# A change to a kernel

A Trainium2 kernel in raw Bass. Each change is traced through the code before it is run; then its result is given, and at the end why.

## The inputs

From the reference program:

~~~python
kernel_name = 'mk_sandwich_d1_jaxref_r8_ccd3b9'
~~~

The reference program's inputs, by name, type and shape:

~~~text
L0_attn_x: float32 [2, 1024, 128]
L0_attn_Wqkv: float32 [384, 128]
L0_attn_Wproj: float32 [128, 128]
L0_attn_bproj: float32 [128]
L0_ffn_Wqkv: float32 [6, 128, 3072]
L0_ffn_q_scale: float32 [6, 64]
L0_ffn_k_scale: float32 [6, 64]
L0_ffn_Wo: float32 [6, 1024, 128]
L0_ffn_ln_g: float32 [6, 128]
L0_ffn_ln_b: float32 [6, 128]
L0_ffn_W1: float32 [6, 128, 682]
L0_ffn_b1: float32 [6, 682]
L0_ffn_W2: float32 [6, 341, 128]
L0_ffn_b2: float32 [6, 128]
~~~

## The kernel

This version passes the check below. Parts that the changes do not touch are left out, as marked.

~~~python
from contextlib import ExitStack
import concourse.bass as bass
from concourse import mybir
F32 = mybir.dt.float32
BF16 = mybir.dt.bfloat16
I32 = mybir.dt.int32
ALU = mybir.AluOpType
ACT = mybir.ActivationFunctionType
AX = mybir.AxisListType
P = 128
B, N, D = 2, 1024, 128
T = B * N
GT = 512
NG = T // GT
NT = T // P
EPS = 1e-5
H1, D1 = 16, 8
QT = N // P
DEPTH, HEADS, DH, WIN = 6, 16, 64, 32
INNER = HEADS * DH
NC = INNER // P
F = 341
# ... lines 23 to 36 left out
SIDE_RING = 3
# ... lines 38 to 40 left out
        for kind, g in side_steps(s):
# ... lines 42 to 49 left out
SIDE_KINDS = ("xT", "mean0", "var0", "oT", "proj", "mean1", "var1", "mean2", "var2")
def first_attention(nc, c, x, wqkv, wproj, bproj, weights):
    with ExitStack() as ctx:
        sb = lambda n, s, d=F32: ctx.enter_context(nc.sbuf_tensor(n, s, d))
        sem = lambda n: ctx.enter_context(nc.semaphore(n))
        side = ctx.enter_context(nc.psum_tensor("side_ps", [P, SIDE_RING, GT], F32))
# ... lines 56 to 61 left out
        qkv = sb("qkv", [P, 4, 3, D1, H1])
        qk_prod = sb("qk_prod", [P, 2, D1, H1, H1])
        pv_prod = sb("pv_prod", [P, 2, H1, D1, H1])
        prob = sb("prob", [P, 2, H1, H1])
        nmax, den = sb("nmax", [P, 2, H1]), sb("den", [P, 2, H1])
        o_tok = sb("o_tok", [P, 2, TPG, D])
        x_loaded, w_loaded, const_loaded = sem("x_loaded"), sem("w_loaded"), sem("p_const_loaded")
        cleared, cast_ready, wT_filled, wT_ready = sem("p_cleared"), sem("cast_ready"), sem("wT_filled"), sem("wT_ready")
        filled = {kind: sem(f"p_{kind}_filled") for kind in SIDE_KINDS}
        drained = [sem(f"side{s}_drained") for s in range(SIDE_RING)]
        sq_ready, log_ready = sem("p_sq_ready"), sem("p_log_ready")
# ... lines 73 to 81 left out
        def slot(kind, g):
            return SIDE_PLACE[kind, g] % SIDE_RING
        def read(kind, g):
            return drained[slot(kind, g)], SIDE_PLACE[kind, g] // SIDE_RING + 1
        def unit(kind, g):
            return side[:, slot(kind, g), :]
        def norm_index(r, g):
            return norms.index((f"mean{r}", g))
        def cols(g):
            return slice(g * GT, (g + 1) * GT)
# ... lines 92 to 103 left out
        with nc.Block() as block:
            @block.sync
            def _(sp):
                for h in range(4):
                    sp.dma_start(xin[:, 4 * h:4 * h + 4, :], x_rows[:, 4 * h:4 * h + 4, :]).then_inc(x_loaded, 16)
# ... lines 109 to 114 stand in the diff
                weights.load_wo(sp, 0)
                weights.load_ffn(sp, 0)
# ... lines 117 to 123 stand in the diff
                pool.wait_ge(cleared, 1)
                nc.gpsimd.memset(c.eps[:], EPS).then_inc(cleared, 1)
                pool.wait_ge(cleared, 2)
                nc.gpsimd.memset(c.xsA[:], 0.0).then_inc(cleared, 1)
                pool.wait_ge(cleared, 3)
                def scale0(g):
                    pool.wait_ge(*read("var0", g))
                    if g >= 2:
                        pool.wait_ge(qkv_filled, TPG * (g - 1))
                    nc.gpsimd.tensor_tensor(xn[:, g % 2, :], xc[:, norm_index(0, g) % 3, :], sd[:, norm_index(0, g) % 3, :],
                                            ALU.mult).then_inc(xn_ready, 1)
# ... lines 135 to 174 left out
            def _(act):
# ... lines 176 to 244 left out
            def _(dve):
# ... lines 246 to 271 left out
                def values(t):
# ... lines 273 to 280 left out
                    nc.vector.tensor_reduce(den[:, t % 2, :], prob[:, t % 2, :, :], AX.X, ALU.add).then_inc(den_ready, 1)
                    dve.wait_ge(den_ready, t + 1)
                    nc.vector.reciprocal(den[:, t % 2, :], den[:, t % 2, :]).then_inc(rec_ready, 1)
                def outputs(t):
# ... lines 285 to 288 left out
                    nc.vector.tensor_reduce(num(t), pv_prod[:, t % 2, :, :, :], AX.X, ALU.add).then_inc(num_ready, 1)
                    dve.wait_ge(num_ready, t + 1)
                    dve.wait_ge(rec_ready, t + 1)
                    if t >= 2 * TPG:
                        dve.wait_ge(filled["oT"], t // TPG - 1)
                    nc.vector.tensor_tensor(o_tok[:, t // TPG % 2, t % TPG, :].rearrange("p (h d) -> p h d", h=H1), num(t),
                                            den[:, t % 2, :, None].broadcast_to([P, H1, D1]), ALU.mult).then_inc(o_ready, 1)
# ... lines 296 to 301 stand in the diff
                        scores(s)
                    if 0 <= s - 1 < NT:
                        soft(s - 1)
                    if 0 <= s - 2 < NT:
                        outputs(s - 2)
                    if 0 <= s - 1 < NT:
                        values(s - 1)
# ... lines 309 to 315 stand in the diff
                    k = SIDE_PLACE[kind, g]
                    if k >= SIDE_RING:
                        pe.wait_ge(drained[k % SIDE_RING], k // SIDE_RING)
                def project(t):
# ... lines 320 to 324 left out
                def mean(r, g):
                    if r == 0:
                        pe.wait_ge(*read("xT", g))
                    elif r == 1:
                        pe.wait_ge(*read("proj", g))
# ... lines 330 to 354 left out
                for s in range(STEPS):
# ... lines 356 to 369 left out
                    for kind, g in side_steps(s):
# ... lines 371 to 374 left out
                        elif kind == "oT":
# ... lines 376 to 379 left out
                            m.then_inc(filled["oT"], 1)
                        elif kind == "proj":
                            pe.wait_ge(*read("oT", g))
                            free("proj", g)
                            nc.tensor.matmul(unit("proj", g), wpT[:], oT[:, g % 2, :], start=True, stop=True).then_inc(filled["proj"], 1)
def shift_copy(nc, src, dst, g):
    col = xcol(g * GT)
# ... lines 387 to 417 stand in the diff
        eng.dma_start(self.w1[:], w1[layer]).then_inc(loaded, 16)
        for part in range(2):
            for i, (off, sz) in enumerate(FCH):
                src = b1[layer, part * F + off:part * F + off + sz].rearrange("(p q) -> p q", q=1)
                eng.dma_start(self.b1[0:sz, part, i:i + 1], src).then_inc(loaded, 16)
        for i, (off, sz) in enumerate(FCH):
            eng.dma_start(self.w2[0:sz, i, :], w2[layer, off:off + sz, :]).then_inc(loaded, 16)
LT = NT
# ... lines 426 to 438 stand in the diff
def pe_order():
    order = []
    for i in range(LAST):
        for kind in STEP:
            n = group_at(i, kind) if kind in ("W", "mean", "var", "h", "y") else tile_at(i, kind)
            if n is not None:
# ... lines 445 to 451 stand in the diff
        s = min(range(RING), key=lambda r: (free[r], r))
        where[kind, n] = (s, used[s])
# ... lines 454 to 460 stand in the diff
        sem = lambda n: ctx.enter_context(nc.semaphore(n))
# ... lines 462 to 469 stand in the diff
        nm, rs = sb("nmax_l", [P, 2, 2, NC]), sb("rsum", [P, 2, NC, 2])
        pT = sb("pT", [P, NC, P])
        oT = sb("oT_grp", [P, NC, GT])
# ... lines 473 to 484 stand in the diff
        xsF_ready, fsq_ready, fln_ready, rsd_ready, norm_ready, xn_ready, gelu_ready, xsA_ready = (sem(n) for n in (
            "xsF_ready", "f_sq_ready", "f_ln_ready", "f_rsd_ready", "f_norm_ready", "f_xn_ready", "gelu_ready", "xsA_ready"))
        def slot(kind, n):
            return WHERE[kind, n][0]
        def read(kind, n):
            return drained[slot(kind, n)], WHERE[kind, n][1] + 1
        def unit(kind, n):
            return ring[:, slot(kind, n), :]
        def tile_col(n):
# ... lines 494 to 499 stand in the diff
            @block.sync
            def _(sp):
                def move(n, dst, w, src, half, of):
                    sp.dma_start(vw[dst, n % 2, w, :, :], v[src, of % 2, half, :, :]).then_inc(windows_ready[n % 2], 16)
                def build_windows(n):
                    sp.wait_ge(*read("v", n))
                    if n >= 2:
                        sp.wait_ge(filled["O"], n - 1)
                    if n == 0:
                        sp.wait_ge(v_cleared, 1)
                    for half in range(2):
                        lo = 64 * half
                        move(n, slice(lo, lo + WIN), 0, slice(P - WIN, P), half, n + 1)
# ... lines 513 to 523 stand in the diff
                    if t == 2 and layer:
                        sp.wait_ge(filled["W"], layer * NG)
                        wt.load_wo(sp, layer)
                    if t == 5 and layer:
                        sp.wait_ge(*read("y", layer * NG - 1))
                        wt.load_ffn(sp, layer)
            @block.gpsimd
            def _(pool):
                def tables(layer):
# ... lines 533 to 560 stand in the diff
                nc.gpsimd.memset(v[P - WIN:, 1, :, :, :], 0.0).then_inc(v_cleared, 1)
                pool.wait_ge(v_cleared, 1)
                def each(body, n):
# ... lines 564 to 574 stand in the diff
            def _(act):
                def evacuate(kind, n, out, in_=None):
                    act.wait_ge(filled[kind], n + 1)
                    nc.scalar.activation(out, unit(kind, n) if in_ is None else in_, ACT.Copy).then_inc(drained[slot(kind, n)], 1)
# ... lines 579 to 598 stand in the diff
                        act.wait_ge(filled["S"], n)
                    else:
                        act.wait_ge(kT_cleared, 1)
                    act.wait_ge(filled["kT"], n + 1)
                    nc.scalar.activation(kT[:, :, n % 2, WIN:], src, ACT.Copy)
                    lead = src[:, :, P - WIN:] if (n + 1) % QT else c.xsA[:, None, 0:XPAD].broadcast_to([P, NC, WIN])
                    nc.scalar.activation(kT[:, :, (n + 1) % 2, 0:WIN], lead, ACT.Copy).then_inc(drained[slot("kT", n)], 1)
                def values(n):
                    if n >= 2:
                        act.wait_ge(filled["O"], n - 1)
                    if n >= 1:
# ... lines 610 to 616 stand in the diff
                        act.wait_ge(filled["O"], n)
                    evacuate("PT", n, pT[:].rearrange("p c t -> p (c t)"))
                def out_columns(n):
                    if n % TPG == 0 and n:
                        act.wait_ge(filled["W"], n // TPG)
                    evacuate("O", n, oT[:, :, (n % TPG) * P:(n % TPG + 1) * P],
                             unit("O", n).rearrange("p (c t) -> p c t", c=NC))
                def ffn_square(g):
                    act.wait_ge(*read("mean", g))
                    nc.scalar.activation(sd[:], xn[:], ACT.Square).then_inc(fsq_ready, 1)
                def ffn_rstd(g):
                    act.wait_ge(filled["var"], g + 1)
                    nc.scalar.activation(sd[:], unit("var", g)[:, 0:GT], ACT.Ln, bias=c.eps[:, 0:1]).then_inc(fln_ready, 1)
                    act.wait_ge(fln_ready, g + 1)
                    nc.scalar.activation(sd[:], sd[:], ACT.Exp, scale=-0.5).then_inc(drained[slot("var", g)], 1)
                def gelu(ch, g):
                    m, sz = g * len(FCH) + ch, FCH[ch][1]
                    act.wait_ge(filled[f"h{ch}"], g + 1)
                    act.wait_ge(wt.ffn_loaded, (g // NG + 1) * wt.FFN)
                    if m >= 2:
                        act.wait_ge(*read(f"h{(m - 2) % len(FCH)}", (m - 2) // len(FCH)))
                    nc.scalar.activation(gl[0:sz, m % 2, :], unit(f"h{ch}", g)[0:sz, 0:GT], ACT.Gelu,
                                         bias=wt.b1[0:sz, 1, ch:ch + 1]).then_inc(gelu_ready, 1)
# ... lines 640 to 643 left out
                def each(body, n):
                    if n is not None:
                        body(n)
                nc.scalar.preload_act_table_set("natural_log_exp_and_others")
                for i in range(LAST):
# ... lines 649 to 691 stand in the diff
                    dve.wait_ge(nm_ready, n + 1)
                    if n >= 2:
                        dve.wait_ge(filled["PT"], n - 1)
                        dve.wait_ge(rs_ready, n - 1)
                    nc.vector.tensor_tensor(prob[:, n % 2].rearrange("p c r k -> p r c k"), by_rc(unit("S", n)),
                                            nm[:, n % 2, :, :, None].broadcast_to([P, 2, NC, 2 * WIN]), ALU.add).then_inc(drained[slot("S", n)], 1)
                def sums(n):
# ... lines 699 to 701 left out
                    nc.vector.tensor_reduce(rs[:, n % 2], prob[:, n % 2], AX.X, ALU.add).then_inc(rs_ready, 1)
                    dve.wait_ge(rs_ready, n + 1)
                    nc.vector.reciprocal(rs[:, n % 2], rs[:, n % 2]).then_inc(rr_ready, 1)
                def add_attention(g):
                    cols = slice((g % NG) * GT, (g % NG + 1) * GT)
                    dve.wait_ge(filled["W"], g + 1)
                    nc.vector.tensor_tensor(c.xT[:, cols], unit("W", g)[:, 0:GT], c.xT[:, cols], ALU.add).then_inc(drained[slot("W", g)], 1)
# ... lines 709 to 715 left out
                    nc.vector.tensor_tensor(xn[:], c.xsF[:, col:col + GT], unit("mean", g)[:, 0:GT],
                                            ALU.subtract).then_inc(drained[slot("mean", g)], 1)
# ... lines 718 to 723 left out
                def gate(ch, g):
# ... lines 725 to 728 left out
                    nc.vector.scalar_tensor_tensor(hh[0:sz, ch, :], unit(f"h{ch}", g)[0:sz, GT:], wt.b1[0:sz, 0, ch:ch + 1],
                                                   gl[0:sz, m % 2, :], ALU.add, ALU.mult).then_inc(drained[slot(f"h{ch}", g)], 1)
                def add_ffn(g):
                    cols = slice((g % NG) * GT, (g % NG + 1) * GT)
                    dve.wait_ge(filled["y"], g + 1)
                    nc.vector.scalar_tensor_tensor(c.xT[:, cols], unit("y", g)[:, 0:GT], wt.b2[:, 0:1], c.xT[:, cols],
                                                   ALU.add, ALU.add).then_inc(drained[slot("y", g)], 1)
                    dve.wait_ge(*read("y", g))
                    if g < GROUPS - NG:
                        shift_copy(nc, c.xT, c.xsA, g % NG).then_inc(xsA_ready, 1)
                def gates(g):
                    for ch in range(len(FCH)):
                        gate(ch, g)
                def each(body, n):
# ... lines 743 to 753 stand in the diff
                    each(soft, tile_at(i, "S"))
                    each(gates, group_at(i, "h"))
            @block.tensor
            def _(pe):
                def window(n, j, r):
                    half = slice(64 * r, 64 * r + 64)
                    if j % 2 == 0:
                        return vw[half, n % 2, j // 2, :, :]
                    return v[half, n % 2, r, :, :] if j == 1 + 2 * r else vw[half, n % 2, 2, :, :]
                for kind, n in ORDER:
                    s, uses = WHERE[kind, n]
                    if uses:
# ... lines 766 to 780 stand in the diff
                            pe.wait_ge(wt.v_loaded[layer % 2], (layer // 2 + 1) * wt.V)
                        wv = wt.qkv[:, layer % 2, 2 * INNER:].rearrange("p (c r d) -> p r c d", r=2, c=NC)
# ... lines 783 to 793 stand in the diff
                            rows = first_tile if j == 0 else 0
                            for r in range(2):
                                half = slice(64 * r, 64 * r + 64)
# ... lines 797 to 803 stand in the diff
                                for j in range(WPT):
                                    m = nc.tensor.matmul(
                                        ps[32 * j:32 * j + 32, r * GT + ch * 64:r * GT + ch * 64 + 64],
                                        qT[64 * r:64 * r + 64, ch, 32 * j:32 * j + 32],
                                        kT[64 * r:64 * r + 64, ch, n % 2, 32 * j:32 * j + 64],
                                        start=False, stop=(ch == NC - 1), skip_group_check=True)
# ... lines 810 to 813 left out
                    elif kind == "O":
                        for part in ("PT", "v"):
                            pe.wait_ge(*read(part, n))
# ... lines 817 to 848 left out
def finish(nc, c, out):
    with ExitStack() as ctx:
        sb = lambda n, s, d=F32: ctx.enter_context(nc.sbuf_tensor(n, s, d))
        sem = lambda n: ctx.enter_context(nc.semaphore(n))
        ps = ctx.enter_context(nc.psum_tensor("fin_ps", [P, 8, GT], F32))
        xc, sd, z, rows = (sb(n, [P, T]) for n in ("e_xc", "e_sd", "e_z", "e_rows"))
        mean_filled, xc_ready, sq_ready, var_filled, log_ready, sd_ready = (sem(f"e_{n}") for n in (
            "mean_filled", "xc", "sq", "var_filled", "log", "sd"))
        y_ready, z_ready, zT_filled, rows_ready, stored = (sem(n) for n in ("y_ready", "z_ready", "zT_filled", "rows_ready", "out_stored"))
        with nc.Block() as block:
            @block.sync
            def _(sp):
# ... lines 861 to 866 left out
            def _(pe):
# ... lines 868 to 883 left out
            def _(act):
# ... lines 885 to 905 left out
            def _(pool):
                for g in range(NG):
                    pool.wait_ge(sd_ready, g + 1)
                    nc.gpsimd.tensor_tensor(grp(z)(g), grp(xc)(g), grp(sd)(g), ALU.mult).then_inc(y_ready, 1)
            @block.vector
            def _(dve):
                for g in range(NG):
                    dve.wait_ge(mean_filled, g + 1)
                    nc.vector.tensor_tensor(grp(xc)(g), grp(c.xT)(g), ps[:, g, :], ALU.subtract).then_inc(xc_ready, 1)
                for g in range(NG):
# ... lines 916 to 935 stand in the diff
def constants():
    import numpy as np
    f = np.float32
    half = np.arange(0, DH, 2, dtype=f)
    inv = (f(1.0) / np.power(f(10000.0), half / f(DH))).astype(f)
    t = np.arange(N, dtype=f)
    ang = (t[:, None] * inv[None, :]).astype(f)
    base = ((half + f(0.4 * DH)) / f(1.4 * DH)).astype(f)
    power = ((t - f(N // 2)) / f(WIN // 2)).astype(f)
# ... lines 945 to 957 stand in the diff
    import numpy as _np
    import concourse.bacc as _bacc
    from concourse import mybir as _mybir
# ... lines 961 to 968 stand in the diff
    args.append(nc.dram_tensor("out", (B, N, D), _mybir.dt.float32, kind="ExternalOutput").ap())
    program(nc, *args)
    r = _run(nc, [arrays], core_ids=[0])
    return r.results[0]["out"]
~~~

## The check

Each version is built for the chip and then run in the instruction-level simulator with its race detector on. The run must end, and the outputs must be finite and agree with the reference within bounds. A version can fail by a data race, a semaphore race, a deadlock, NaN or inf, wrong values, a read of memory that it has not written, or a refusal by the build. The simulator fills memory that was never written with NaN and refuses most reads of bytes that still belong to an earlier tile.

## Change 1, to the kernel above

~~~diff
--- before.py
+++ after.py
@@ -109,6 +109,8 @@
                 sp.dma_start(wp_in[:], wproj).then_inc(w_loaded, 16)
                 sp.dma_start(bp[:], bproj.rearrange("(p o) -> p o", o=1)).then_inc(w_loaded, 16)
                 sp.dma_start(c.rope[:], c.rope_dram).then_inc(const_loaded, 16)
+                sp.dma_start(c.ropeT[:], c.ropeT_dram).then_inc(const_loaded, 16)
+                sp.dma_start(c.qs[:], c.qs_dram).then_inc(const_loaded, 16)
                 weights.load_scales(sp, 0)
                 for part in range(3):
                     weights.load_qkv(sp, 0, part)
@@ -117,7 +119,7 @@
                 weights.load_scales(sp, 1)
                 for part in range(3):
                     weights.load_qkv(sp, 1, part)
-                sp.wait_ge(const_loaded, 16)
+                sp.wait_ge(const_loaded, 48)
             @block.gpsimd
             def _(pool):
                 nc.gpsimd.memset(c.ones_d[:], 1.0 / D).then_inc(cleared, 1)
@@ -296,6 +298,7 @@
                 dve.wait_ge(w_loaded, 80)
                 nc.vector.tensor_copy(c.identb[:], c.ident[:]).then_inc(cast_ready, 1)
                 nc.vector.tensor_copy(c.mask[:], c.mask32[:]).then_inc(cast_ready, 1)
+                nc.vector.tensor_reduce(c.quarters[:], c.ident[:].rearrange("p (h d) -> p h d", h=4), AX.X, ALU.add).then_inc(cast_ready, 1)
                 centre(0, 0)
                 for s in range(STEPS):
                     if s < NT:
@@ -309,7 +312,7 @@
                     for kind, g in side_steps(s):
                         if kind[:4] == "mean":
                             centre(int(kind[4]), g)
-                dve.wait_ge(cast_ready, 2)
+                dve.wait_ge(cast_ready, 3)
             @block.tensor
             def _(pe):
                 def free(kind, g):
@@ -387,31 +390,30 @@
     nc.vector.tensor_copy(dst[0:64, col:col + GT], src[0:64, g * GT:(g + 1) * GT])
     return nc.vector.tensor_copy(dst[64:P, col + 1:col + 1 + GT], src[64:P, g * GT:(g + 1) * GT])
 class Weights:
-    SCALES, QK, V, WO, FFN = 32, 32, 16, 64, 16 * 13
-    def __init__(self, nc, ctx, wqkv, qs, ks, wo, lg, lb, w1, b1, w2, b2):
+    SCALES, QK, V, WO, FFN = 16, 32, 16, 64, 16 * 13
+    def __init__(self, nc, ctx, wqkv, ks, wo, lg, lb, w1, b1, w2, b2):
         sb = lambda n, s, d=F32: ctx.enter_context(nc.sbuf_tensor(n, s, d))
-        self.dram = (wqkv, qs, ks, wo, lg, lb, w1, b1, w2, b2)
+        self.dram = (wqkv, ks, wo, lg, lb, w1, b1, w2, b2)
         self.qkv, self.wo = sb("w_qkv", [P, 2, 3 * INNER]), sb("w_o", [P, NC, D])
-        self.scales = sb("qk_scales", [P, 2, 2, DH])
+        self.scales = sb("k_scales", [P, 2, DH])
         self.lg, self.lb, self.b2 = sb("ln_g", [P, 1]), sb("ln_b", [P, 1]), sb("b2", [P, 1])
         self.w1, self.b1, self.w2 = sb("w1", [P, 2 * F]), sb("b1", [P, 2, len(FCH)]), sb("w2", [P, len(FCH), D])
         self.scales_loaded, self.qk_loaded, self.v_loaded = (
             [ctx.enter_context(nc.semaphore(f"{n}{b}")) for b in range(2)] for n in ("w_scales_loaded", "w_qk_loaded", "w_v_loaded"))
         self.wo_loaded, self.ffn_loaded = (ctx.enter_context(nc.semaphore(n)) for n in ("w_o_loaded", "w_ffn_loaded"))
     def load_scales(self, eng, layer):
-        for i, t in enumerate(self.dram[1:3]):
-            eng.dma_start(self.scales[:, layer % 2, i, :], t[layer:layer + 1, :].broadcast_to([P, DH])).then_inc(self.scales_loaded[layer % 2], 16)
+        eng.dma_start(self.scales[:, layer % 2, :], self.dram[1][layer:layer + 1, :].broadcast_to([P, DH])).then_inc(self.scales_loaded[layer % 2], 16)
     def load_qkv(self, eng, layer, part):
         cols = slice(part * INNER, (part + 1) * INNER)
         loaded = (self.v_loaded if part == 2 else self.qk_loaded)[layer % 2]
         eng.dma_start(self.qkv[:, layer % 2, cols], self.dram[0][layer, :, cols]).then_inc(loaded, 16)
     def load_wo(self, eng, layer):
-        src = self.dram[3][layer].rearrange("(m a r d) o -> a r d m o", a=2, r=2, d=DH)
+        src = self.dram[2][layer].rearrange("(m a r d) o -> a r d m o", a=2, r=2, d=DH)
         for a in range(2):
             for r in range(2):
                 eng.dma_start(self.wo[64 * a:64 * a + 64, 4 * r:4 * r + 4, :], src[a, r]).then_inc(self.wo_loaded, 16)
     def load_ffn(self, eng, layer):
-        lg, lb, w1, b1, w2, b2 = self.dram[4:]
+        lg, lb, w1, b1, w2, b2 = self.dram[3:]
         loaded = self.ffn_loaded
         for dst, src in ((self.lg, lg), (self.lb, lb), (self.b2, b2)):
             eng.dma_start(dst[:], src[layer].rearrange("(p q) -> p q", q=1)).then_inc(loaded, 16)
@@ -426,13 +428,15 @@
 TILES = DEPTH * LT
 GROUPS = DEPTH * NG
 RING = 4
-LATE = {"q": 0, "k": 0, "v": 1, "qT": 1, "kT": 1, "S": 1, "PT": 3, "O": 3, "W": 7, "mean": 8, "var": 8, "h": 9, "y": 10}
-STEP = ("q", "PT", "k", "qT", "W", "O", "kT", "mean", "y", "v", "var", "S", "h")
+LATE = {"q": 0, "k": 0, "v": 1, "qs": 1, "kT": 1, "S": 1, "PT": 3, "O": 3, "W": 7, "mean": 8, "var": 8, "h": 9, "y": 10}
+STEP = ("q", "PT", "k", "qs", "W", "O", "kT", "mean", "y", "v", "var", "S", "h")
 LAST = TILES + LATE["y"] + 1
 SS_SCALE = float(2 ** 20)
 def tile_at(i, kind):
     n = i - LATE[kind]
     return n if 0 <= n < TILES else None
+def norms_at(i):
+    return i if i <= TILES else None
 def group_at(i, kind):
     g, r = divmod(i - LATE[kind], TPG)
     return g if r == 0 and 0 <= g < GROUPS else None
@@ -445,7 +449,7 @@
                 order += [(f"h{ch}", n) for ch in range(len(FCH))] if kind == "h" else [(kind, n)]
     return order
 ORDER = pe_order()
-HOLD = {'q': 4, 'k': 3, 'S': 2, 'var': 2, 'kT': 1, 'mean': 1, 'h2': 2, 'qT': 1, 'h1': 2, 'PT': 1}
+HOLD = {'q': 4, 'k': 3, 'S': 2, 'var': 2, 'kT': 1, 'mean': 1, 'h2': 2, 'qs': 1, 'h1': 2, 'PT': 1}
 def assign_slots():
     free, used, where = [0] * RING, [0] * RING, {}
     for k, (kind, n) in enumerate(ORDER):
@@ -454,7 +458,7 @@
         free[s], used[s] = k + 1 + HOLD.get(kind, 1), used[s] + 1
     return where
 WHERE = assign_slots()
-KINDS = ("q", "k", "v", "qT", "kT", "S", "PT", "O", "W", "mean", "var", "h0", "h1", "h2", "y")
+KINDS = ("q", "k", "v", "qs", "kT", "S", "PT", "O", "W", "mean", "var", "h0", "h1", "h2", "y")
 def layers(nc, c, wt):
     with ExitStack() as ctx:
         sb = lambda n, s, d=F32: ctx.enter_context(nc.sbuf_tensor(n, s, d))
@@ -462,8 +466,9 @@
         ring = ctx.enter_context(nc.psum_tensor("ring", [P, RING, 2 * GT], F32))
         sqr = sb("squares", [P, 2, INNER])
         rot, rot2 = sb("rot", [P, 2, 2, INNER]), sb("rot2", [P, 2, INNER])
+        sqh = sb("square_sums", [P, NC // 2, P])
         ss, yv = sb("ss", [P, 2 * HEADS]), sb("rsqrt", [P, 2 * HEADS])
-        rope = sb("rope_layer", [P, 2, 2, 2, QT, DH])
+        rope = sb("rope_layer", [P, 2, 2, QT, DH])
         qT, kT = sb("qT", [P, NC, P]), sb("kT", [P, NC, 2, WIN + P])
         v, vw = sb("v_tok", [P, 2, 2, NC, DH]), sb("v_win", [P, 2, 3, NC, DH])
         prob = sb("l_prob", [P, 2, NC, 2, 2 * WIN])
@@ -473,12 +478,14 @@
         xn, sd = sb("f_xn", [P, GT]), sb("f_sd", [P, GT])
         gl, hh = sb("gelu", [P, 2, GT]), sb("hidden", [P, len(FCH), GT])
         kT_cleared, v_cleared = sem("kT_cleared"), sem("v_cleared")
+        q_moved = [sem(f"q_blocks{b}_moved") for b in range(2)]
+        sqh_ready, scaled_ready = sem("sqh_ready"), sem("prob_scaled")
         windows_ready = [sem(f"v_windows{b}_ready") for b in range(2)]
         filled = {kind: sem(f"{kind}_filled_l") for kind in KINDS}
         drained = [sem(f"slot{s}_drained") for s in range(RING)]
         rope_ready = sem("rope_ready")
-        sq_ready, t1_ready, rot_ready, unit_ready = (
-            [sem(f"{n}_{x}_ready") for x in "qk"] for n in ("sq", "t1", "rot", "unit"))
+        sq_ready, t1_ready, rot_ready = ([sem(f"{n}_{x}_ready") for x in "qk"] for n in ("sq", "t1", "rot"))
+        unit_ready, qs_negated = sem("unit_k_ready"), sem("qs_negated")
         ss_ready, clamp_ready, ln_done, rsqrt_ready = sem("ss_ready"), sem("clamp_ready"), sem("ss_ln_ready"), sem("rsqrt_ready")
         nm_ready, exp_ready, rs_ready, rr_ready, pn_ready = (sem(n) for n in (
             "nm_ready", "exp_ready", "rsum_ready", "rrec_ready", "pnorm_ready"))
@@ -494,6 +501,8 @@
             return xcol((n % LT) * P)
         def windows(n):
             return windows_ready[n % 2], 16 * 8 * (n // 2 + 1)
+        def moved(n):
+            return q_moved[n % 2], 16 * 8 * (n // 2 + 1)
         def by_rc(ap):
             return ap.rearrange("p (r c k) -> p r c k", r=2, c=NC)
         with nc.Block() as block:
@@ -513,11 +522,24 @@
                         move(n, slice(lo + WIN, lo + 64), 0, slice(0, WIN), half, n)
                         move(n, slice(lo, lo + 64), 1, slice(WIN, P - WIN), half, n)
                         move(n, slice(lo, lo + 64), 2, slice(64 - lo, P - lo), half, n)
+                def move_q(n):
+                    sp.wait_ge(rot_ready[0], n + 1)
+                    if n >= 1:
+                        sp.wait_ge(filled["S"], n)
+                    for b in range(2):
+                        for r in range(2):
+                            src = 64 * b + 32 * r
+                            for e in range(2):
+                                dst = 64 * r + 32 * e
+                                sp.dma_start(qT[dst:dst + 32, 4 * b:4 * b + 4, :],
+                                             rot[src:src + 32, 0, n % 2, e * GT:(e + 1) * GT].rearrange("p (c t) -> p c t", t=P)
+                                             ).then_inc(q_moved[n % 2], 16)
                 for n in range(TILES):
+                    move_q(n)
                     build_windows(n)
                     layer, t = divmod(n, LT)
                     if t == 0 and 1 <= layer < DEPTH - 1:
-                        sp.wait_ge(rope_ready, 6 * (layer + 1))
+                        sp.wait_ge(rope_ready, 3 * (layer + 1))
                         wt.load_scales(sp, layer + 1)
                         for part in range(3):
                             wt.load_qkv(sp, layer + 1, part)
@@ -533,28 +555,33 @@
                     pool.wait_ge(wt.scales_loaded[layer % 2], (layer // 2 + 1) * wt.SCALES)
                     if layer >= 2:
                         pool.wait_ge(*read("k", (layer - 1) * LT - 1))
-                    for x in range(2):
-                        nc.gpsimd.tensor_tensor(rope[:, layer % 2, x, 0, :, :], c.rope[:, :, 2 * x, :],
-                                                wt.scales[:, layer % 2, x, None, :].broadcast_to([P, QT, DH]), ALU.mult).then_inc(rope_ready, 1)
-                        for half in range(2):
-                            mine, other = slice(32 * half, 32 * half + 32), slice(32 - 32 * half, 64 - 32 * half)
-                            nc.gpsimd.tensor_tensor(rope[:, layer % 2, x, 1, :, mine], c.rope[:, :, 2 * x + 1, mine],
-                                                    wt.scales[:, layer % 2, x, None, other].broadcast_to([P, QT, DH // 2]),
-                                                    ALU.mult).then_inc(rope_ready, 1)
+                    nc.gpsimd.tensor_tensor(rope[:, layer % 2, 0, :, :], c.rope[:, :, 0, :],
+                                            wt.scales[:, layer % 2, None, :].broadcast_to([P, QT, DH]), ALU.mult).then_inc(rope_ready, 1)
+                    for half in range(2):
+                        mine, other = slice(32 * half, 32 * half + 32), slice(32 - 32 * half, 64 - 32 * half)
+                        nc.gpsimd.tensor_tensor(rope[:, layer % 2, 1, :, mine], c.rope[:, :, 1, mine],
+                                                wt.scales[:, layer % 2, None, other].broadcast_to([P, QT, DH // 2]),
+                                                ALU.mult).then_inc(rope_ready, 1)
                 def join(x, n):
                     pool.wait_ge(t1_ready[x], n + 1)
                     pool.wait_ge(*read("qk"[x], n))
                     nc.gpsimd.tensor_tensor(rot[:, x, n % 2, :], rot[:, x, n % 2, :], rot2[:, x, :], ALU.add).then_inc(rot_ready[x], 1)
-                def scale(x, n):
+                def scale_keys(n):
                     pool.wait_ge(rsqrt_ready, n + 1)
-                    pool.wait_ge(rot_ready[x], n + 1)
-                    hv = rot[:, x, n % 2, :].rearrange("p (h d) -> p h d", h=HEADS)
-                    nc.gpsimd.tensor_tensor(hv, hv, yv[:, x * HEADS:(x + 1) * HEADS, None].broadcast_to([P, HEADS, DH]),
-                                            ALU.mult).then_inc(unit_ready[x], 1)
+                    pool.wait_ge(rot_ready[1], n + 1)
+                    hv = rot[:, 1, n % 2, :].rearrange("p (h d) -> p h d", h=HEADS)
+                    nc.gpsimd.tensor_tensor(hv, hv, yv[:, HEADS:, None].broadcast_to([P, HEADS, DH]), ALU.mult).then_inc(unit_ready, 1)
+                def scale_scores(n):
+                    pool.wait_ge(rsqrt_ready, n + 2)
+                    pool.wait_ge(*read("S", n))
+                    nc.gpsimd.tensor_tensor(prob[:, n % 2], prob[:, n % 2],
+                                            yv[:, 0:HEADS].rearrange("p (c r) -> p c r", r=2)[:, :, :, None].broadcast_to([P, NC, 2, 2 * WIN]),
+                                            ALU.mult).then_inc(scaled_ready, 1)
                 def normalise(n):
                     pool.wait_ge(rr_ready, n + 1)
                     nc.gpsimd.tensor_tensor(prob[:, n % 2], prob[:, n % 2], rs[:, n % 2, :, :, None].broadcast_to([P, NC, 2, 2 * WIN]),
                                             ALU.mult).then_inc(pn_ready, 1)
+                nc.gpsimd.tensor_scalar(c.nqs[:], c.qs[:, :, 1], -1.0, None, ALU.mult).then_inc(qs_negated, 1)
                 tables(0)
                 nc.gpsimd.memset(kT[:], 0.0).then_inc(kT_cleared, 1)
                 pool.wait_ge(kT_cleared, 1)
@@ -564,11 +591,11 @@
                     if n is not None:
                         body(n)
                 for i in range(TILES + 3):
+                    each(scale_scores, tile_at(i - 1, "S"))
                     each(lambda n: join(0, n), tile_at(i, "q"))
                     each(lambda n: join(1, n), tile_at(i, "k"))
                     each(normalise, tile_at(i - 1, "S"))
-                    each(lambda n: scale(0, n), tile_at(i, "q"))
-                    each(lambda n: scale(1, n), tile_at(i, "k"))
+                    each(scale_keys, tile_at(i, "k"))
                     if i % LT == 7 and i // LT + 1 < DEPTH:
                         tables(i // LT + 1)
             @block.scalar
@@ -579,20 +606,17 @@
                 def square(x, n):
                     act.wait_ge(filled["qk"[x]], n + 1)
                     if n >= 1:
-                        act.wait_ge(ss_ready, 2 * (n - 1) + x + 1)
+                        act.wait_ge((sqh_ready, ss_ready)[x], n)
                     nc.scalar.activation(sqr[:, x, :], unit("qk"[x], n), ACT.Square).then_inc(sq_ready[x], 1)
                 def rsqrt(n):
                     act.wait_ge(clamp_ready, n + 1)
                     if n >= 1:
-                        act.wait_ge(unit_ready[0], n)
-                        act.wait_ge(unit_ready[1], n)
+                        act.wait_ge(unit_ready, n)
+                    if n >= 2:
+                        act.wait_ge(scaled_ready, n - 1)
                     nc.scalar.activation(yv[:], ss[:], ACT.Ln, scale=SS_SCALE).then_inc(ln_done, 1)
                     act.wait_ge(ln_done, n + 1)
                     nc.scalar.activation(yv[:], yv[:], ACT.Exp, scale=-0.5).then_inc(rsqrt_ready, 1)
-                def q_columns(n):
-                    if n >= 1:
-                        act.wait_ge(filled["S"], n)
-                    evacuate("qT", n, qT[:].rearrange("p c t -> p (c t)"))
                 def k_columns(n):
                     src = unit("kT", n).rearrange("p (c t) -> p c t", c=NC)
                     if n >= 1:
@@ -610,7 +634,7 @@
                         act.wait_ge(*windows(n - 1))
                     evacuate("v", n, v[:, n % 2, :, :, :].rearrange("p r c d -> p (r c d)"))
                 def exponentials(n):
-                    act.wait_ge(*read("S", n))
+                    act.wait_ge(scaled_ready, n + 1)
                     nc.scalar.activation(prob[:, n % 2], prob[:, n % 2], ACT.Exp, scale=8.0 * SS_SCALE).then_inc(exp_ready, 1)
                 def prob_columns(n):
                     if n >= 1:
@@ -649,43 +673,78 @@
                     each(lambda n: square(0, n), tile_at(i, "q"))
                     each(prob_columns, tile_at(i, "PT"))
                     each(lambda n: square(1, n), tile_at(i, "k"))
-                    each(q_columns, tile_at(i, "qT"))
                     each(exponentials, tile_at(i - 1, "S"))
                     each(out_columns, tile_at(i, "O"))
                     each(k_columns, tile_at(i, "kT"))
                     each(ffn_square, group_at(i, "mean"))
                     each(ffn_rstd, group_at(i, "var"))
                     each(values, tile_at(i, "v"))
-                    each(rsqrt, tile_at(i, "q"))
+                    each(rsqrt, norms_at(i))
                     each(gelus, group_at(i, "h"))
             @block.vector
             def _(dve):
-                def rotate(x, n):
+                def rotate_columns(n):
+                    def cols(ap):
+                        return ap.rearrange("p (c t) -> p c t", t=P)
+                    def table(w):
+                        return c.ropeT[:, w, None, (n % QT) * P:(n % QT + 1) * P].broadcast_to([P, NC // 2, P])
+                    layer, ps = n // LT, unit("q", n)
+                    half = [slice(e * GT, (e + 1) * GT) for e in range(2)]
+                    dve.wait_ge(sq_ready[0], n + 1)
+                    if n == 0:
+                        dve.wait_ge(qs_negated, 1)
+                    if n >= 2:
+                        dve.wait_ge(*moved(n - 2))
+                    for e in range(2):
+                        m = nc.vector.scalar_tensor_tensor(cols(rot[:, 0, n % 2, half[e]]), cols(ps[:, half[e]]),
+                                                           c.qs[:, layer, e:e + 1], table(0), ALU.mult, ALU.mult)
+                    m.then_inc(t1_ready[0], 1)
+                    if n >= 1:
+                        dve.wait_ge(rot_ready[0], n)
+                    for e in range(2):
+                        by = c.qs[:, layer, 0:1] if e else c.nqs[:, layer:layer + 1]
+                        m = nc.vector.scalar_tensor_tensor(cols(rot2[:, 0, half[e]]), cols(ps[:, half[1 - e]]), by, table(1),
+                                                           ALU.mult, ALU.mult)
+                    m.then_inc(drained[slot("q", n)], 1)
+                def rotate_rows(n):
                     def heads(ap):
                         return ap.rearrange("p (h e d) -> p h e d", h=HEADS, e=2)
                     def table(k):
-                        return rope[:, (n // LT) % 2, x, k, n % QT, :].rearrange(
+                        return rope[:, (n // LT) % 2, k, n % QT, :].rearrange(
                             "p (o e d) -> p o e d", o=1, e=2).broadcast_to([P, HEADS, 2, DH // 2])
-                    kind = "qk"[x]
-                    dve.wait_ge(sq_ready[x], n + 1)
-                    if n % LT == 0 and x == 0:
-                        dve.wait_ge(rope_ready, 6 * (n // LT + 1))
+                    dve.wait_ge(sq_ready[1], n + 1)
+                    if n % LT == 0:
+                        dve.wait_ge(rope_ready, 3 * (n // LT + 1))
                     if n >= 2:
-                        dve.wait_ge(filled["qT" if x == 0 else "kT"], n - 1)
-                    nc.vector.tensor_tensor(heads(rot[:, x, n % 2, :]), heads(unit(kind, n)), table(0), ALU.mult).then_inc(t1_ready[x], 1)
+                        dve.wait_ge(filled["kT"], n - 1)
+                    nc.vector.tensor_tensor(heads(rot[:, 1, n % 2, :]), heads(unit("k", n)), table(0), ALU.mult).then_inc(t1_ready[1], 1)
                     if n >= 1:
-                        dve.wait_ge(rot_ready[x], n)
-                    nc.vector.tensor_tensor(heads(rot2[:, x, :]), heads(unit(kind, n))[:, :, ::-1, :], table(1),
-                                            ALU.mult).then_inc(drained[slot(kind, n)], 1)
+                        dve.wait_ge(rot_ready[1], n)
+                    nc.vector.tensor_tensor(heads(rot2[:, 1, :]), heads(unit("k", n))[:, :, ::-1, :], table(1),
+                                            ALU.mult).then_inc(drained[slot("k", n)], 1)
+                def query_sums(n):
+                    dve.wait_ge(sq_ready[0], n + 1)
+                    if n >= 1:
+                        dve.wait_ge(filled["qs"], n)
+                    nc.vector.tensor_tensor(sqh[:].rearrange("p c t -> p (c t)"), sqr[:, 0, 0:GT], sqr[:, 0, GT:],
+                                            ALU.add).then_inc(sqh_ready, 1)
+                def query_lengths(n):
+                    dve.wait_ge(filled["qs"], n + 1)
+                    dve.wait_ge(ln_done, n + 1)
+                    nc.vector.tensor_scalar(ss[:, 0:HEADS].rearrange("p (b c r) -> p c b r", b=2, r=2),
+                                            unit("qs", n)[:, 0:HEADS].rearrange("p (c b r) -> p c b r", b=2, r=2),
+                                            1e-24, None, ALU.max).then_inc(drained[slot("qs", n)], 1)
                 def lengths(n):
                     if n >= 1:
                         dve.wait_ge(ln_done, n)
-                    for x in range(2):
-                        dve.wait_ge(sq_ready[x], n + 1)
-                        nc.vector.tensor_reduce(ss[:, x * HEADS:(x + 1) * HEADS], sqr[:, x, :].rearrange("p (h d) -> p h d", h=HEADS),
+                    if n == 0:
+                        nc.vector.memset(ss[:, 0:HEADS], 1.0)
+                    if n < TILES:
+                        dve.wait_ge(sq_ready[1], n + 1)
+                        nc.vector.tensor_reduce(ss[:, HEADS:], sqr[:, 1, :].rearrange("p (h d) -> p h d", h=HEADS),
                                                 AX.X, ALU.add).then_inc(ss_ready, 1)
-                    dve.wait_ge(ss_ready, 2 * n + 2)
-                    nc.vector.tensor_scalar(ss[:], ss[:], 1e-24, None, ALU.max).then_inc(clamp_ready, 1)
+                        dve.wait_ge(ss_ready, n + 1)
+                    nc.vector.tensor_scalar(ss[:, HEADS:], ss[:, HEADS:], 1e-24, None, ALU.max).then_inc(clamp_ready, 1)
                 def soft(n):
                     dve.wait_ge(filled["S"], n + 1)
                     nc.vector.tensor_reduce(nm[:, n % 2], by_rc(unit("S", n)), AX.X, ALU.max, negate=True).then_inc(nm_ready, 1)
@@ -743,11 +802,13 @@
                     if n is not None:
                         body(n)
                 for i in range(LAST):
-                    each(lambda n: rotate(0, n), tile_at(i, "q"))
-                    each(lambda n: rotate(1, n), tile_at(i, "k"))
+                    each(rotate_columns, tile_at(i, "q"))
+                    each(query_sums, tile_at(i, "q"))
+                    each(query_lengths, tile_at(i, "qs"))
+                    each(rotate_rows, tile_at(i, "k"))
                     each(sums, tile_at(i - 1, "S"))
                     each(centre, group_at(i, "mean"))
-                    each(lengths, tile_at(i, "q"))
+                    each(lengths, norms_at(i))
                     each(add_attention, group_at(i, "W"))
                     each(add_ffn, group_at(i, "y"))
                     each(affine, group_at(i, "var"))
@@ -766,15 +827,22 @@
                         pe.wait_ge(drained[s], uses)
                     ps = unit(kind, n)
                     if kind in ("q", "k"):
-                        x, layer, t = "qk".index(kind), n // LT, n % LT
+                        layer, t = n // LT, n % LT
                         if kind == "q" and layer and t % TPG == 0:
                             pe.wait_ge(xsA_ready, (layer - 1) * NG + t // TPG + 1)
                         if t == 0:
                             pe.wait_ge(wt.qk_loaded[layer % 2], (layer // 2 + 1) * wt.QK)
-                        for h in range(2):
-                            f = x * INNER + h * GT
-                            m = nc.tensor.matmul(ps[:, h * GT:(h + 1) * GT], c.xsA[:, tile_col(n):tile_col(n) + P],
-                                                 wt.qkv[:, layer % 2, f:f + GT], start=True, stop=True)
+                        x_cols = c.xsA[:, tile_col(n):tile_col(n) + P]
+                        if kind == "q":
+                            for e in range(2):
+                                for ch in range(NC // 2):
+                                    at = e * GT + ch * P
+                                    m = nc.tensor.matmul(ps[:, at:at + P], wt.qkv[:, layer % 2, at:at + P], x_cols, start=True, stop=True)
+                        else:
+                            for h in range(2):
+                                f = INNER + h * GT
+                                m = nc.tensor.matmul(ps[:, h * GT:(h + 1) * GT], x_cols, wt.qkv[:, layer % 2, f:f + GT],
+                                                     start=True, stop=True)
                     elif kind == "v":
                         layer = n // LT
                         if n % LT == 0:
@@ -783,11 +851,14 @@
                         for r in range(2):
                             m = nc.tensor.matmul(ps[:, r * GT:(r + 1) * GT], c.xsA[:, tile_col(n):tile_col(n) + P], wv[:, r, :, :],
                                                  start=True, stop=True)
-                    elif kind in ("qT", "kT"):
-                        x = "qk".index(kind[0])
-                        pe.wait_ge(unit_ready[x], n + 1)
+                    elif kind == "qs":
+                        pe.wait_ge(sqh_ready, n + 1)
+                        for ch in range(NC // 2):
+                            m = nc.tensor.matmul(ps[:, 4 * ch:4 * ch + 4], sqh[:, ch, :], c.quarters[:], start=True, stop=True)
+                    elif kind == "kT":
+                        pe.wait_ge(unit_ready, n + 1)
                         for ch in range(NC):
-                            m = nc.tensor.transpose(ps[:, ch * P:(ch + 1) * P], rot[:, x, n % 2, ch * P:(ch + 1) * P], c.ident[:])
+                            m = nc.tensor.transpose(ps[:, ch * P:(ch + 1) * P], rot[:, 1, n % 2, ch * P:(ch + 1) * P], c.ident[:])
                     elif kind == "S":
                         first_tile = int(n % QT == 0)
                         for j in range(WPT):
@@ -797,7 +868,7 @@
                                 nc.tensor.matmul(ps[32 * j:32 * j + 32, r * GT:(r + 1) * GT], c.identb[half, 64 * r:64 * r + WIN],
                                                  c.mask[half, rows, None, :].broadcast_to([64, NC, 2 * WIN]),
                                                  start=True, stop=False, skip_group_check=True)
-                        pe.wait_ge(*read("qT", n))
+                        pe.wait_ge(*moved(n))
                         pe.wait_ge(*read("kT", n))
                         for ch in range(NC):
                             for r in range(2):
@@ -916,20 +987,22 @@
                     dve.wait_ge(y_ready, g + 1)
                     nc.vector.tensor_tensor(grp(z)(g), grp(z)(g), grp(c.x1)(g), ALU.add).then_inc(z_ready, 1)
 class Chip:
-    def __init__(self, nc, ctx, ident, rope, mask):
+    def __init__(self, nc, ctx, ident, rope, ropeT, mask, qs):
         sb = lambda n, s, d=F32: ctx.enter_context(nc.sbuf_tensor(n, s, d))
         self.ident_dram, self.rope_dram, self.mask_dram = ident, rope, mask
+        self.ropeT_dram, self.qs_dram = ropeT, qs
         self.ident, self.identb = sb("ident", [P, P]), sb("identb", [P, P], BF16)
         self.ones_d, self.eps = sb("ones_d", [P, P]), sb("eps", [P, 1])
         self.mask32, self.mask = sb("mask32", [P, 2, 2 * WIN]), sb("mask", [P, 2, 2 * WIN], BF16)
-        self.rope = sb("rope", [P, QT, 4, DH])
+        self.rope, self.ropeT = sb("rope", [P, QT, 2, DH]), sb("ropeT", [P, 2, N])
+        self.qs, self.nqs, self.quarters = sb("q_scales", [P, DEPTH, 2]), sb("q_scales_neg", [P, DEPTH]), sb("quarters", [P, 4])
         self.x0, self.xT = sb("x0", [P, T]), sb("xT", [P, T])
         self.x1 = self.x0
         self.xsA, self.xsF = sb("xsA", [P, B * XB]), sb("xsF", [P, B * XB])
-def program(nc, x, wqkv1, wproj, bproj, wqkv, qs, ks, wo, lg, lb, w1, b1, w2, b2, ident, rope, mask, out):
+def program(nc, x, wqkv1, wproj, bproj, wqkv, qs, ks, wo, lg, lb, w1, b1, w2, b2, ident, rope, ropeT, mask, out):
     with ExitStack() as ctx:
-        c = Chip(nc, ctx, ident, rope, mask)
-        wt = Weights(nc, ctx, wqkv, qs, ks, wo, lg, lb, w1, b1, w2, b2)
+        c = Chip(nc, ctx, ident, rope, ropeT, mask, qs)
+        wt = Weights(nc, ctx, wqkv, ks, wo, lg, lb, w1, b1, w2, b2)
         first_attention(nc, c, x, wqkv1, wproj, bproj, wt)
         layers(nc, c, wt)
         finish(nc, c, out)
@@ -945,13 +1018,13 @@
     scale = np.power(base[None, :], power[:, None]).astype(f)
     cos, sin = np.cos(ang).astype(f), np.sin(ang).astype(f)
     rec = (f(1.0) / scale).astype(f)
-    tab = np.stack([np.concatenate([a, b], -1) for a, b in (
-        (cos * scale, cos * scale), (-sin * scale, sin * scale), (cos * rec, cos * rec), (-sin * rec, sin * rec))], 1)
-    tab = np.ascontiguousarray(tab.reshape(QT, P, 4, DH).transpose(1, 0, 2, 3)).astype(f)
+    tab = np.stack([np.concatenate([a, b], -1) for a, b in ((cos * rec, cos * rec), (-sin * rec, sin * rec))], 1)
+    tabT = np.ascontiguousarray(np.tile(np.stack([(cos * scale).T, (sin * scale).T], 1), (4, 1, 1))).astype(f)
+    tab = np.ascontiguousarray(tab.reshape(QT, P, 2, DH).transpose(1, 0, 2, 3)).astype(f)
     i, j = np.arange(P)[:, None] % WIN, np.arange(2 * WIN)[None, :] - WIN
     ordinary = np.where((j > i) | (i > j + WIN), f(NEG), f(0))
     start = np.where(j < 0, f(NEG), ordinary)
-    return np.eye(P, dtype=f), tab, np.ascontiguousarray(np.stack([ordinary, start], 1)).astype(f)
+    return np.eye(P, dtype=f), tab, tabT, np.ascontiguousarray(np.stack([ordinary, start], 1)).astype(f)
 _INS = ["L0_attn_x", "L0_attn_Wqkv", "L0_attn_Wproj", "L0_attn_bproj", "L0_ffn_Wqkv", "L0_ffn_q_scale", "L0_ffn_k_scale",
         "L0_ffn_Wo", "L0_ffn_ln_g", "L0_ffn_ln_b", "L0_ffn_W1", "L0_ffn_b1", "L0_ffn_W2", "L0_ffn_b2"]
 def kernel(**inputs):
@@ -961,8 +1034,13 @@
     from concourse.bass_utils import run_bass_kernel_spmd as _run
     nc = _bacc.Bacc("TRN2", target_bir_lowering=False, num_devices=1)
     arrays, args = {}, []
-    ident, rope, mask = constants()
-    for name, a in [(n, inputs[n]) for n in _INS] + [("ident", ident), ("rope", rope), ("mask", mask)]:
+    ident, rope, ropeT, mask = constants()
+    given = dict(inputs)
+    w = _np.asarray(inputs["L0_ffn_Wqkv"])
+    q_cols = w[:, :, 0:INNER].reshape(DEPTH, D, 2, NC // 2, 2, 2, DH // 2).transpose(0, 1, 5, 3, 2, 4, 6).reshape(DEPTH, D, INNER)
+    given["L0_ffn_Wqkv"] = _np.concatenate([q_cols, w[:, :, INNER:]], 2)
+    given["L0_ffn_q_scale"] = _np.tile(_np.asarray(inputs["L0_ffn_q_scale"]).reshape(DEPTH, 2, DH // 2).transpose(2, 0, 1), (4, 1, 1))
+    for name, a in [(n, given[n]) for n in _INS] + [("ident", ident), ("rope", rope), ("ropeT", ropeT), ("mask", mask)]:
         a = _np.ascontiguousarray(a)
         arrays[f"in_{name}"] = a
         args.append(nc.dram_tensor(f"in_{name}", a.shape, _mybir.dt.from_np(a.dtype), kind="ExternalInput").ap())
~~~

### Trace

1. The hunks, in order.
 - First block, sync: `c.ropeT` and `c.qs` are loaded on `const_loaded`, and the wait goes from 16 to 48.
 - First block, vector: `c.quarters` is reduced from `c.ident`, `cast_ready` to 3.
 - `Weights`: query scales leave, `SCALES` is 16, `dram` indices move down by one.
 - Schedule: `qT` becomes `qs` with the same lateness, place and hold; `norms_at` is added.
 - `layers` buffers: `sqh` is new and `rope_layer` halves. Semaphores `q_moved`, `sqh_ready`, `scaled_ready`, `qs_negated` are added.
 - Sync: `move_q` fills `qT` by eight DMAs.
 - GpSimd: single key tables, `scale_keys`, `scale_scores`, `c.nqs`.
 - Scalar: `q_columns` goes; waits change in `square`, `rsqrt`, `exponentials`.
 - Vector: `rotate_columns`, `rotate_rows`, `query_sums`, `query_lengths`, new `lengths`.
 - Tensor: transposed q product, `qs` product, S waits `moved(n)`.
 - Host: new tables, permuted q columns, tiled q scales.

2. Constants. Three DMAs of 16 make 48. `c.ident` is read after `dve.wait_ge(w_loaded, 80)`, the guard of the existing `identb` copy. The reduce is the third increment, matching `cast_ready, 3`. `c.qs` and `c.ropeT` are first read in the next block, after the sync wait of 48. `c.nqs` is written by GpSimd and guarded at n=0 by `dve.wait_ge(qs_negated, 1)`.

3. Weights indices. `dram` is (wqkv, ks, wo, lg, lb, w1, b1, w2, b2). `[1]` is ks, `[2]` is wo, and `[3:]` has six items for six names. One scale DMA gives 16. `tables` makes 3 increments, so layer L needs 3(L+1), as `rotate_rows` and sync wait.

4. Column permutation. Original axes are b(2), c(4), r(2), e(2), d(32), with head 8b+2c+r. `transpose(0,1,5,3,2,4,6)` gives column e·512+c·128+64b+32r+d. The q product with `at = e * GT + ch * P` puts partition 64b+32r+d and token columns in half e, chunk c. `move_q` reads partitions 64b+32r of half e and writes partitions 64r+32e of chunks 4b..4b+3. S uses chunk 4b+c, rows 64r..64r+63, so the head is 2(4b+c)+r. That equals the kT transpose's head, and d runs e·32+d. Shapes are [32,4,128] on both sides, and partitions come from dim 0 on each side.

5. Rotation. Half 0 is q0·qs0·cos plus q1·(−qs1)·sin. Half 1 is q1·qs1·cos plus q0·qs0·sin. This is the old formula with "mine" and "other" scales. `tabT` is (32,2,N) tiled to (128,2,N), indexed by (n % QT)·128. Key tables 2 and 3 became 0 and 1, and the indices follow. Each vector instruction has one PSUM input, the other input and scalar in SBUF, which the Trainium skill's PSUM page permits.

6. Lengths. `quarters[p,h]` is 1 for p//32=h. `qs` columns are 4c+2b+r; `query_lengths` reads (c b r) and writes (b c r), index 8b+2c+r = head. The yv view (c r) over 16 gives head 2c+r, matching `prob`'s chunk and r. Only columns 0:16 are filled and only those are read. Four start=True matmuls share a bank, but none accumulates, so cleared bits do no harm.

7. Is the query norm paired with its own tile? DVE i=0: `lengths(0)` memsets ss[0:16], clamps keys, and `rsqrt(0)` runs. DVE i=1: `query_lengths(0)` waits ln_done 1, then `lengths(1)` gives clamp_ready 2. `rsqrt(1)` therefore holds q of tile 0 and k of tile 1, and `scale_scores(0)` waits rsqrt_ready 2. Last: i=96 `query_lengths(95)`, then `lengths(96)` without a reduce and `rsqrt(96)` gives 97, which `scale_scores(95)` waits at GpSimd i=97. The loop reaches i=98.

8. Is yv overwritten early? `rsqrt(n)` waits unit_ready n for `scale_keys(n-1)` and scaled_ready n-1 for `scale_scores(n-2)`. Those are all readers of the previous contents. For ss, both DVE writers wait for the Ln that read it. The query clamp has no semaphore to ACT of its own, but the later `clamp_ready` instruction is on the same strictly FIFO vector queue. The Trainium skill's vector page warns of same-engine read-after-write; here no vector instruction reads the query half, and the key clamp waits `ss_ready`.

9. Scale of the scores. Unnormalised q times key·2^-10, then times 2^-10/|q|, then Exp scale 8·2^20 gives 8·cos. Subtracting the maximum before a positive factor commutes. The mask is now multiplied by 2^-10/|q| before Exp. `NEG` is left out; at −1 the exponent would still be −8192/|q|. Its value cannot be checked, a small residual doubt.

10. rot, rot2, qT. `rotate_columns(n)` waits moved(n-2) before rewriting `rot[:, 0, n % 2]`, and rot_ready n before rot2. `join` waits t1_ready and read("q"). Each parity gets 8·16=128 per tile: n=0 gives 128, n=2 gives 256, n=95 gives 6144 = 128·48. Can tile n+2's increments fill tile n's count? `move_q(n+2)` needs rot_ready n+3, whose `rotate_columns(n+2)` waited moved(n). No. qT rewriting waits filled["S"] n, so S(n-1) has read it, and S(n) waits all 128.

11. sqr and sqh. `square(0,n)` waits sqh_ready n; `square(1,n)` waits ss_ready n, now one per tile. `query_sums(n)` waits filled["qs"] n before rewriting sqh.

12. Does that last wait close a cycle? At i, TensorE runs q(i), PT(i-3), k(i), qs(i-1), while DVE stops between `rotate_columns(i)` and `rotate_rows(i)`. A cycle needs qs(i-1) to take k(i)'s slot. Early slots by hand: q0→0, k0→1, q1→2, k1→3, qs0→0 (q0, drained), qs1→0 (v0, drained), qs2→1 (S1, drained at DVE i=2), qs3→0 (S2). With PT at position p, k's free is p+5 against PT's p+2, so k(i) is never the minimum. PT's own drain is on ACT before `square(1,i)`. No cycle.

13. Sync queue. `move_q(n)` follows `build_windows(n-1)`, which needs v(n-1) and O(n-3), both before S(n-1) in TensorE iteration n; S(n), which needs moved(n), comes in iteration n+1. At n=16L+5 sync waits for y of group 4L-1, in TensorE iteration 16L+6, ahead of v and S there; `move_q(16L+5)` was already issued. At n=16L+2 the W wait belongs to iteration 16L+3, before kT and S. The queue moves on.

14. GpSimd order at i: `scale_scores(i-2)` needs rsqrt_ready i from ACT iteration i-1 and S from DVE iteration i-1. `exponentials(i-2)` then proceeds, `sums(i-2)` follows, then `normalise`; `scale_keys(i)` needs `rsqrt(i)`, which waits only unit_ready i and scaled_ready i-1. Closed. `prob` passes DVE, GpSimd, ACT, each on a semaphore.

15. Space. `layers` changes by −8192−512−4096+8192+2048+88 bytes, a net drop. The other blocks grow by 3672 bytes; their totals cannot be formed.

16. Forecast: the change is consistent. The riskiest new access is the DMA rewrite of `qT` from `rot`, closed by `sp.wait_ge(filled["S"], n)`, `sp.wait_ge(rot_ready[0], n + 1)` and `dve.wait_ge(*moved(n - 2))`. Remaining doubt is the unseen `NEG` and builder limits. A pass is expected.

Verdict before the run: it passes the check (chance of passing: 87 in 100).

### Result

The version passed the check. It also gave the right result on a Trainium2 chip.

## Why change 1 passed

A near version read memory that it had not written, or went out of bounds:

~~~text
RuntimeError: Attempt to read data for sbuf tensor ss (id: 52) accessed memory that's potentially conflicting with
  - xn (line 53, 
~~~

From that version to this one:

~~~diff
--- before.py
+++ after.py
@@ -738,4 +738,6 @@
                     if n >= 1:
                         dve.wait_ge(ln_done, n)
+                    if n == 0:
+                        nc.vector.memset(ss[:, 0:HEADS], 1.0)
                     if n < TILES:
                         dve.wait_ge(sq_ready[1], n + 1)
~~~

The query half of `ss` is the weak point. `query_lengths(0)` writes it one DVE iteration after `lengths(0)`, yet `rsqrt(0)` reads both halves: `nc.scalar.activation(yv[:], ss[:], ACT.Ln, scale=SS_SCALE)`. The line that keeps this legal is `nc.vector.memset(ss[:, 0:HEADS], 1.0)` under `if n == 0:`. It stands before the clamp that raises `clamp_ready`, which `rsqrt(0)` awaits, on a queue that the Trainium skill's PSUM page calls strict FIFO.

The near version differs only in lacking those two lines. Its message names a read of `ss` that conflicts with `xn`, a buffer of `first_attention` whose space has been given up. The printed message names no instruction; the Ln of `rsqrt(0)` is the likely reader. The rule, that most reads of bytes still belonging to an earlier tile are refused, comes from the check and the message. The first logarithm's query columns reach no result: `scale_keys` takes `yv[:, HEADS:, None]`, and `scale_scores(0)` waits `rsqrt_ready` 2, after `yv` is rewritten. Harm on a chip without the memset is therefore unlikely, but not run.

Later passes pair query tile n-1 with key tile n, and `norms_at` adds the extra pass that serves query tile 95.

The trace in hindsight. The forecast was right. Step 7 decided it: it follows the skewed pairing and records that "`lengths(0)` memsets ss[0:16]". It never says that `rsqrt(0)` would otherwise read unwritten bytes, and step 16 ranks the `qT` rewrite as the riskiest access instead.

Step 14 is false where it says `rsqrt(i)` "waits only unit_ready i and scaled_ready i-1". It also waits `clamp_ready` i+1. That clamp follows `query_lengths(i-1)`, so `qs(i-1)` is in the chain too; step 12 supports that part.

Recounted and correct: the early slots, 128·48 = 6144, 3672 bytes and 8192. Step 9 left `NEG` open and step 15 the space total; the pass settles both for this version and these inputs.

To carry over. When a change fills one half of a buffer an iteration later than the other while a consumer still reads the whole buffer, check who writes the late half before the consumer's first trip, even if that trip's result is discarded.
